# A change to a kernel

A Trainium2 kernel in raw Bass. Each change is traced through the code before it is run; then its result is given, and at the end why.

## The inputs

From the reference program:

~~~python
kernel_name = 'mk_audio_tower_d1_tok_audfeat1024_r4_d98b23'
~~~

The reference program's inputs, by name, type and shape:

~~~text
x: float32 [32, 750, 256]
L0_attn_Wq: float32 [256, 256]
L0_attn_Wk: float32 [256, 256]
L0_attn_Wv: float32 [256, 256]
L0_attn_Wb: float32 [256, 4]
L0_attn_conv_q_w: float32 [256, 4]
L0_attn_conv_k_w: float32 [256, 4]
L0_attn_conv_v_w: float32 [256, 4]
L0_attn_fir_short_w: float32 [4, 64, 3]
L0_attn_fir_long_w: float32 [4, 64, 63]
L0_attn_mlp_w1: float32 [288, 512]
L0_attn_mlp_b1: float32 [512]
L0_attn_mlp_w2: float32 [512, 16]
L0_attn_mlp_b2: float32 [16]
L0_attn_gate_log_temp: float32 [4]
L0_attn_o_norm_w: float32 [64]
L0_attn_Wo: float32 [256, 256]
L0_ffn_proj_w: float32 [6, 256]
L0_ffn_anchors: float32 [6, 6]
L0_ffn_routing_temp: float32 []
L0_ffn_w1: float32 [6, 256, 128]
L0_ffn_w2: float32 [6, 128, 256]
~~~

## The kernel

This version passes the check below. Parts that the changes do not touch are left out, as marked.

~~~python
from contextlib import ExitStack
import concourse.bass as bass
from concourse import mybir
F32 = mybir.dt.float32
ALU = mybir.AluOpType
ACT = mybir.ActivationFunctionType
AX = mybir.AxisListType
P = 128
D = 256
HALF = D // P
SEG, STEP = 256, 2
BLK = 3
T = BLK * P
NH, DH = 4, 64
# ... lines 15 to 32 left out
    def now(self, it, k=None):
        return self.sem, (it + self.primed) * self.per + (self.per if k is None else k)
    def before(self, it, back=1):
# ... lines 36 to 38 left out
def audio_tower(nc, x, w, out):
    NB = x.shape[0]
    NSYS = NB * NM * NQ // P
    with ExitStack() as ctx:
        def sem(name):
            return ctx.enter_context(nc.semaphore(name))
        def banks():
            return [c.enter_context(nc.psum_tensor(f"bank{n}", [P, 512], F32)) for n in range(8)]
# ... lines 47 to 60 left out
        def sb(name, shape):
            return ctx.enter_context(nc.sbuf_tensor(name, shape, F32))
# ... lines 63 to 93 left out
def first_phase(nc, x, w, shared, v_all):
    NB, dram, bank, ident, upper, expanded = (shared[k] for k in ("NB", "dram", "bank", "ident", "upper", "expanded"))
    with ExitStack() as c:
        def sb(name, shape):
            return c.enter_context(nc.sbuf_tensor(name, shape, F32))
# ... lines 99 to 102 left out
        loaded = c.enter_context(nc.semaphore("p1_weights"))
# ... lines 104 to 200 left out
        with nc.Block() as block:
# ... lines 202 to 212 left out
            def _(sp):
                for n, name in enumerate(("Wq", "Wk", "Wv")):
                    sp.dma_start(wqkv[:, :, n * D:(n + 1) * D],
                                 w[name].rearrange("(a p) n -> p a n", a=HALF)).then_inc(loaded, 16)
                    sp.dma_start(convw[:, n * HALF:(n + 1) * HALF, :],
                                 w[f"conv_{name[1]}_w"].rearrange("(a p) k -> p a k", a=HALF)).then_inc(loaded, 16)
                sp.wait_ge(started, 2)
                sp.dma_start(wb[:, :, 2 * NH:], w["Wb"].rearrange("(a p) n -> p a n", a=HALF)).then_inc(loaded, 16)
                sp.dma_start(firw[:, :, :], w["fir_short_w"].rearrange("(a g) v k -> (g v) a k", a=HALF)).then_inc(loaded, 16)
                sp.dma_start(flw[:, :, :], w["fir_long_w"].rearrange("(a g) v k -> (g v) a k", a=HALF)).then_inc(loaded, 16)
                sp.wait_ge(loaded, 16 * 9)
                sp.wait_ge(setup, 5)
                sp.dma_start(dram["taps"].rearrange("(a p) n -> p a n", a=HALF), flr[:, :, :]).then_inc(loaded, 16)
                sp.wait_ge(loaded, 16 * 10)
            @block.gpsimd
            def _(pool):
# ... lines 229 to 231 left out
                pool.wait_ge(loaded, 16 * 9)
# ... lines 233 to 694 left out
def third_phase_weights(nc, ctx):
    def sb(name, shape):
        return ctx.enter_context(nc.sbuf_tensor(name, shape, F32))
# ... lines 698 to 710 left out
    loaded = ctx.enter_context(nc.semaphore("p3_weights"))
    return dict(w1g=w1g, w1s=w1s, b1g=b1g, w2g=w2g, b2g=b2g, wo=wo, onw=onw, router=router, anchors=anchors,
                rclip=rclip, w1e=w1e, w2e=w2e, itemp=itemp, loaded=loaded)
def load_third_phase_weights(nc, sp, w, tail):
    def load(dst, src):
        sp.dma_start(dst, src).then_inc(tail["loaded"], 16)
# ... lines 717 to 733 left out
def second_phase(nc, shared, v_all):
# ... lines 735 to 737 left out
    with ExitStack() as c:
        def sb(name, shape):
            return c.enter_context(nc.sbuf_tensor(name, shape, F32))
# ... lines 741 to 832 left out
def third_phase(nc, w, out, shared, tail):
    NB, dram, bank, ident, upper = (shared[k] for k in ("NB", "dram", "bank", "ident", "upper"))
    with ExitStack() as c:
        def sb(name, shape):
            return c.enter_context(nc.sbuf_tensor(name, shape, F32))
# ... lines 838 to 841 left out
        loaded = tail["loaded"]
# ... lines 843 to 861 left out
        ta = sb("ta", [P, BLK * D])
# ... lines 863 to 925 left out
        fsw_ready, vw_ready = signal("fsw_ready"), signal("vw_ready")
# ... lines 927 to 954 left out
        with nc.Block() as block:
            @block.sync
            def _(sp):
# ... lines 958 to 965 left out
                sp.wait_ge(loaded, 16 * 20)
            @block.scalar
            def _(act):
                act.wait_ge(loaded, 16 * 20)
# ... lines 970 to 997 left out
        with nc.Block() as block:
# ... lines 999 to 1027 left out
            def _(pe):
# ... lines 1029 to 1044 left out
                def merge_a(n):
                    pe.wait_ge(loaded, 1)
# ... lines 1047 to 1053 left out
                def merge_b(n):
                    pe.wait_ge(loaded, 1)
# ... lines 1056 to 1058 left out
                            u22 = UF[f + SC:f + 2 * SC, m, f + SC:f + 2 * SC]
                            mm = pe.matmul(bank[f // DH][f:f + SC, m * SC:(m + 1) * SC],
                                           P1[f + SC:f + 2 * SC, m, :], u22, start=True, stop=True, skip_group_check=True)
                            if f == 0:
                                mm = pe.matmul(bank[0][SC:2 * SC, m * SC:(m + 1) * SC], u22, P1[SC:2 * SC, m, :],
                                               start=True, stop=True, skip_group_check=True)
                    mm.then_inc(u12_ready.sem, 1)
                def merge_c(n):
                    pe.wait_ge(loaded, 1)
                    pe.wait_ge(*u12_copied.now(n))
                    for m in range(NM):
                        mm = pe.matmul(bank[m // 6][DH:P, (m % 6) * DH:(m % 6 + 1) * DH],
                                       ATM[0:DH, m, P + DH:2 * P], TL[0:DH, m, :], start=True, stop=True, skip_group_check=True)
                    mm.then_inc(p1b_ready.sem, 1)
                def merge_d(n):
                    pe.wait_ge(loaded, 1)
                    pe.wait_ge(*p1b_copied.now(n))
                    for m in range(NM):
                        mm = pe.matmul(bank[m // 6][0:DH, (m % 6) * DH:(m % 6 + 1) * DH],
                                       P1B[DH:P, m, :], UF[DH:P, m, DH:P], start=True, stop=True, skip_group_check=True)
                    mm.then_inc(u12b_ready.sem, 1)
                def kb_state(n, s, b):
                    kbT = chans(pa[s], KBT)
                    cols = slice(b * P, (b + 1) * P)
                    pe.wait_ge(*s_copied.now(n, b))
                    pe.wait_ge(*d_ready.now(n, b))
                    for h in range(NH):
                        mm = pe.matmul(bank[h % 2][:, (h // 2) * DH:(h // 2 + 1) * DH],
                                       kbT[head_rows(h), h // 2, cols], S[head_rows(h), h // 2, :], start=True, stop=True)
                    mm.then_inc(r_ready.sem, 1)
                def q_state(n, s, b):
                    qT = chans(pa[s], QT)
                    cols = slice(b * P, (b + 1) * P)
                    pe.wait_ge(*r_copied.now(n, b))
                    for h in range(NH):
                        pe.matmul(bank[h % 2][:, P + (h // 2) * DH:P + (h // 2 + 1) * DH],
                                  qT[head_rows(h), h // 2, cols], S[head_rows(h), h // 2, :],
                                  start=(h < 2), stop=False, skip_group_check=True)
                def updates(n, b, e=None, k=None):
                    if b == 0:
                        pe.wait_ge(*u12b_copied.now(n))
                    if k is not None:
                        pe.wait_ge(*acc_done.now(e, BLK * k))
                    for h in range(NH):
                        mm = pe.matmul(bank[2][:, h * DH:(h + 1) * DH], UF[:, even_heads_first(b, h), :],
                                       R[:, h, :] if b else VB[:, h, :], start=True, stop=True)
                    mm.then_inc(w_ready.sem, 1)
                def state_update(n, s, b, e=None, k=None):
                    ktok = toks(pa[s], KTOK)
                    if k is not None:
                        pe.wait_ge(*he_ready.now(e, k + 1))
                    pe.wait_ge(*w_copied.now(n, b + 1))
                    for h in range(NH):
                        mm = pe.matmul(bank[6][head_rows(h), T + (h // 2) * DH:T + (h // 2 + 1) * DH],
                                       ktok[:, b, h * DH:(h + 1) * DH], W[:, h, :], start=True, stop=True)
                    mm.then_inc(s_ready.sem, 1)
                def outputs(n, b):
                    if b == 0:
                        pe.wait_ge(*u12b_copied.now(n))
                    pe.wait_ge(*w_copied.now(n, b + 1))
                    for h in range(NH):
                        mm = pe.matmul(bank[h % 2][:, P + (h // 2) * DH:P + (h // 2 + 1) * DH],
                                       ATM[:, even_heads_first(b, h), 0:P], W[:, h, :],
# ... lines 1122 to 1127 stand in the diff
                        mm = pe.transpose(bank[3][0:GATE_S, b * P:(b + 1) * P],
                                          SG[:, b, :, :, :].rearrange("p r m h -> p (r m h)"), ident[:, :])
                    mm.then_inc(sgT_ready.sem, 1)
                def gate_x(s, m):
                    for a in range(HALF):
                        pe.matmul(mlp_bank[m][:, 0:T], w1g[:, a, m * P:(m + 1) * P], chans(pb[s], XNT)[:, a, :], start=(a == 0), stop=False)
                def gate_s(m):
                    pe.matmul(mlp_bank[m][:, 0:T], w1s[:, m * P:(m + 1) * P], SGT[:, :], start=False, stop=True)\
                        .then_inc(mlp_ready.sem, 1)
                def gate_out(it):
                    pe.wait_ge(*g1_ready.now(it))
                    for m in range(MC):
                        mm = pe.matmul(bank[5][0:4 * NH, 0:T], w2g[:, m, :], GH[:, m, :], start=(m == 0), stop=(m == MC - 1))
                    mm.then_inc(lT_ready.sem, 1)
                def transpose_logits(it):
                    pe.wait_ge(loaded, 1)
                    pe.wait_ge(*lT_copied.now(it))
                    for b in range(BLK):
                        mm = pe.transpose(bank[4][:, b * 4 * NH:(b + 1) * 4 * NH], LT[:, b * P:(b + 1) * P], ident[0:4 * NH, 0:4 * NH])
                    mm.then_inc(logits_ready.sem, 1)
                def transpose_mixture(it, s):
                    pe.wait_ge(*on_ready.now(it))
                    for a in range(HALF):
                        for b in range(BLK):
                            m = b * NH + a * 2
                            mm = pe.transpose(bank[3 + a][:, b * P:(b + 1) * P],
                                              DL[s][:, m:m + 2, :].rearrange("p m d -> p (m d)"), ident[:, :])
                        mm.then_inc(onT_ready.sem, 1)
                def project_out(it):
                    pe.wait_ge(*onT0_copied.now(it))
                    pe.wait_ge(*onT1_copied.now(it))
                    for b in range(BLK):
                        for a in range(HALF):
                            mm = pe.matmul((bank[5], bank[3])[b // 2][:, (b % 2) * D:(b % 2 + 1) * D], ONT[:, a, b * P:(b + 1) * P],
                                           wo[:, a, :], start=(a == 0), stop=(a == HALF - 1))
                    mm.then_inc(wo_ready.sem, 1)
                def transpose_y(e):
                    pe.wait_ge(*y_ready.now(e))
                    for a in range(HALF):
                        for b in range(BLK):
                            mm = pe.transpose(bank[4 + a][:, b * P:(b + 1) * P],
                                              y[:, b * D + a * P:b * D + (a + 1) * P], ident[:, :])
                        mm.then_inc(yT_ready.sem, 1)
                def route(e):
                    pe.wait_ge(*yT0_copied.now(e))
                    pe.wait_ge(*yT1_copied.now(e))
                    for a in range(HALF):
                        mm = pe.matmul(bank[3][0:ND, 0:T], router[:, a, :], YT[:, a, :], start=(a == 0), stop=(a == HALF - 1))
                    mm.then_inc(z_ready.sem, 1)
                def transpose_q(e):
                    pe.wait_ge(loaded, 1)
                    pe.wait_ge(*acc_done.before(e))
                    pe.wait_ge(*q_ready.now(e))
                    for b in range(BLK):
                        mm = pe.transpose(bank[7][:, b * ND:(b + 1) * ND], qT_[:, b * P:(b + 1) * P], ident[0:ND, 0:ND])
                    mm.then_inc(qtok_ready.sem, 1)
                def hidden(e, k, n=None, b=None):
                    if b is not None:
                        pe.wait_ge(*s_copied.now(n, b + 1))
                    if k:
                        pe.wait_ge(*he_ready.now(e, k))
                    else:
                        pe.wait_ge(*he_ready.before(e))
# ... lines 1191 to 1198 left out
                        pe.wait_ge(*acc_done.now(e, BLK * k))
                    else:
                        pe.wait_ge(*route_step.now(e, 1))
                    for b in range(BLK):
                        mm = pe.matmul(expert_bank(b), HE[k % 2][:, b * P:(b + 1) * P], w2e[:, k, :], start=True, stop=True)
                    mm.then_inc(eo_ready.sem, 1)
                def body(n=None, it=None, e=None, s=0, npair=None, ipair=None):
                    o = 1 - s
                    have_n, have_it, have_e = n is not None, it is not None, e is not None
                    if have_n:
                        pe.wait_ge(*pa_loaded[o].now(npair))
                        products(n, o, 0)
                        products(n, o, 1)
                        products(n, o, 2)
                        products(n, o, 3)
                    if have_e:
                        transpose_y(e)
                    if have_n:
                        products(n, o, 4)
                        pe.wait_ge(*vb_ready.now(n))
                        products(n, o, 5)
                    if have_e:
                        route(e)
                        hidden(e, 0)
                    if have_it:
                        pe.wait_ge(*pb_loaded[s].now(ipair))
                        gate_x(s, 0)
                        gate_x(s, 1)
                        transpose_stats(it)
                    if have_e:
                        transpose_q(e)
                    if have_n:
                        merge_a(n)
                    if have_it:
                        pe.wait_ge(*sgT_copied.now(it))
                        gate_s(0)
                        gate_s(1)
                        gate_x(s, 2)
                        gate_s(2)
                    if have_n:
                        merge_b(n)
                    if have_it:
                        pe.wait_ge(*g1_ready.now(it, 1))
                        gate_x(s, 3)
                        gate_s(3)
                    if have_n:
                        merge_c(n)
                        merge_d(n)
                    if have_it:
                        gate_out(it)
                    for b in range(BLK):
                        k = 2 * b
                        if have_n:
                            if have_e and b:
                                updates(n, b, e, k)
                            else:
                                updates(n, b)
                        if have_it and b == 0:
                            transpose_logits(it)
                        if have_e:
                            hidden(e, k + 1)
                            if have_n:
# ... lines 1261 to 1274 stand in the diff
                            expert_out(e, k + 1)
                        if b < 2 and have_n:
                            kb_state(n, o, b + 1)
                        if b < 2 and have_e:
                            if have_n:
                                hidden(e, k + 2, n, b)
                            else:
                                hidden(e, k + 2)
                        if b < 2 and have_n:
                            q_state(n, o, b + 1)
                body(n=0, s=1, npair=0)
                body(n=1, it=0, s=0, npair=0, ipair=0)
                with pe.Fori(0, NB // 2 - 1) as i:
                    body(2 * i + 2, 2 * i + 1, 2 * i, 1, i + 1, i)
                    body(2 * i + 3, 2 * i + 2, 2 * i + 1, 0, i + 1, i + 1)
                body(it=NB - 1, e=NB - 2, s=1, ipair=NB // 2 - 1)
                body(e=NB - 1, s=0)
            @block.scalar
            def _(act):
                def copy(dst, src):
                    return act.activation(dst, src, ACT.Copy)
                def blocks(n, rows, width):
                    return bank[n][rows, 0:384].rearrange("p (m c) -> p m c", c=width)
                def copy_update(n, b):
                    act.wait_ge(*w_ready.now(n, b + 1))
                    if b == 0:
                        act.wait_ge(*o_ready.before(n))
                    else:
                        act.wait_ge(*o_ready.now(n, b))
                    copy(W[:, :, :].rearrange("p h d -> p (h d)"), bank[2][:, 0:D]).then_inc(w_copied.sem, 1)
                def gelu_gate(it, m):
                    act.wait_ge(*mlp_ready.now(it, m + 1))
                    act.activation(GH[:, m, :], mlp_bank[m][:, 0:T], ACT.Gelu, bias=b1g[:, m:m + 1]).then_inc(g1_ready.sem, 1)
                def gelu_expert(e, k):
                    act.wait_ge(*hid_ready.now(e, k + 1))
                    if k >= 2:
                        act.wait_ge(*eo_ready.now(e, k - 1))
                    else:
                        act.wait_ge(*eo_ready.before(e))
                    act.activation(HE[k % 2][:, :], bank[6][:, 0:T], ACT.Gelu_apprx_tanh).then_inc(he_ready.sem, 1)
                def body(n=None, it=None, e=None, s=0):
                    if e is not None:
                        act.wait_ge(*yT_ready.now(e, 1))
                        act.wait_ge(*hid_ready.before(e))
                        copy(YT[:, 0, :], bank[4][:, 0:T]).then_inc(yT0_copied.sem, 1)
                    if it is not None:
                        act.wait_ge(*vmax_ready.now(it))
                        act.activation(SG[:, :, :, 1, :].rearrange("p b r h -> p r b h"),
                                       st1[:, :, :].rearrange("p r (b h) -> p r b h", b=BLK), ACT.Sqrt).then_inc(std_ready.sem, 1)
                    if e is not None:
                        act.wait_ge(*z_ready.now(e))
                        act.wait_ge(*qtok_ready.before(e))
                        act.activation(qT_[:, :], bank[3][0:ND, 0:T], ACT.Tanh, scale=1.0 / 0.3)\
                            .then_inc(q_ready.sem, 1)
                        act.wait_ge(*lr_ready.now(e))
                        act.activation(ex[:, :, :], rank[:, :, :], ACT.Exp).then_inc(er_ready.sem, 1)
                    if it is not None:
                        act.wait_ge(*sgT_ready.now(it))
                        copy(SGT[:, :], bank[3][0:GATE_S, 0:T]).then_inc(sgT_copied.sem, 1)
                    if n is not None:
                        act.wait_ge(*p1_ready.now(n))
                        copy(P1[SC:2 * SC, :, :], blocks(0, slice(SC, 2 * SC), SC))
                        copy(P1[3 * SC:P, :, :], blocks(1, slice(3 * SC, P), SC)).then_inc(p1_copied.sem, 1)
                    if it is not None:
                        gelu_gate(it, 0)
                        gelu_gate(it, 1)
                        gelu_gate(it, 2)
                    if n is not None:
                        act.wait_ge(*u12_ready.now(n))
                        copy(UF[0:SC, :, SC:2 * SC], blocks(0, slice(0, SC), SC))
                        copy(TL[SC:2 * SC, :, 0:SC], blocks(0, slice(SC, 2 * SC), SC))
                        copy(UF[2 * SC:3 * SC, :, 3 * SC:P], blocks(1, slice(2 * SC, 3 * SC), SC)).then_inc(u12_copied.sem, 1)
                    if it is not None:
                        gelu_gate(it, 3)
                    if n is not None:
                        act.wait_ge(*p1b_ready.now(n))
                        copy(P1B[DH:P, 0:6, :], blocks(0, slice(DH, P), DH))
                        copy(P1B[DH:P, 6:NM, :], blocks(1, slice(DH, P), DH)).then_inc(p1b_copied.sem, 1)
                        act.wait_ge(*u12b_ready.now(n))
                        copy(UF[0:DH, 0:6, DH:P], blocks(0, slice(0, DH), DH))
                        copy(UF[0:DH, 6:NM, DH:P], blocks(1, slice(0, DH), DH)).then_inc(u12b_copied.sem, 1)
                    if it is not None:
                        act.wait_ge(*lT_ready.now(it))
                        act.wait_ge(*logits_ready.before(it))
                        copy(LT[:, :], bank[5][0:4 * NH, 0:T]).then_inc(lT_copied.sem, 1)
                    if e is not None:
                        gelu_expert(e, 0)
                    if n is not None:
                        copy_update(n, 0)
                    if it is not None:
                        act.wait_ge(*lg_ready.now(it))
                        act.activation(WT[:, :, :], L[:, :, :], ACT.Exp).then_inc(wexp_ready.sem, 1)
                    if e is not None:
                        gelu_expert(e, 1)
# ... lines 1369 to 1380 stand in the diff
                    if e is not None:
                        gelu_expert(e, 5)
                    if it is not None:
                        act.wait_ge(*onT_ready.now(it, 1))
                        copy(ONT[:, 0, :], bank[3][:, 0:T]).then_inc(onT0_copied.sem, 1)
                body(n=0, s=1)
                body(n=1, it=0, s=0)
                with act.Fori(0, NB // 2 - 1) as i:
                    body(2 * i + 2, 2 * i + 1, 2 * i, 1)
                    body(2 * i + 3, 2 * i + 2, 2 * i + 1, 0)
                body(it=NB - 1, e=NB - 2, s=1)
                body(e=NB - 1, s=0)
            @block.vector
            def _(dve):
                def mask(n, k):
                    e = (k % 2) * (NM // 2) + (k // 2) * 2
                    dve.wait_ge(*qk_ready.now(n, k + 1))
                    dve.tensor_tensor(ATM[:, e:e + 2, :], bank[k % 2][:, :].rearrange("p (m c) -> p m c", m=2),
                                      upper[:, :].unsqueeze(1).broadcast_to([P, 2, 2 * P]), ALU.mult).then_inc(masked.sem, 1)
                def transpose_diagonals(n):
                    dve.wait_ge(*uf_loaded.now(n))
                    dve.wait_ge(*p1b_copied.before(n))
                    dve.transpose(TL[0:SC, :, 0:SC], UF[0:SC, :, 0:SC])
                    dve.transpose(TL[SC:2 * SC, :, SC:2 * SC], UF[SC:2 * SC, :, SC:2 * SC])
                    dve.transpose(TL[2 * SC:3 * SC, :, 0:SC], UF[2 * SC:3 * SC, :, 2 * SC:3 * SC]).then_inc(tdiag_ready.sem, 1)
                def input_stats(n, s, pair):
                    dve.wait_ge(*pb_loaded[s].now(pair))
                    dve.wait_ge(*fl_loaded[s].now(pair))
                    for m in range(NM):
                        dve.bn_stats(ST[:, 0, m, :], heads(pb[s], FSF)[:, m, :])
                        dve.bn_stats(ST[:, 1, m, :], heads(fl[s], 0)[:, m, :])
                        dve.bn_stats(ST[:, 3, m, :], heads(pa[s], VTOK)[:, m, :])
                def remainder(n, b):
                    dve.wait_ge(*r_ready.now(n, b))
                    for odd in range(2):
                        r = dve.tensor_tensor(R[:, odd::2, :], VB[:, b * NH + odd:(b + 1) * NH:2, :],
                                              bank[odd][:, 0:2 * DH].rearrange("p (m d) -> p m d", m=2), ALU.subtract)
                    r.then_inc(r_copied.sem, 1)
                def state(n, b):
                    dve.wait_ge(*s_ready.now(n, b + 1))
                    new = bank[6][:, T:T + 2 * DH].rearrange("p (m d) -> p m d", m=2)
                    if b == 0:
                        dve.tensor_copy(S[:, :, :], new).then_inc(s_copied.sem, 1)
                    else:
                        dve.tensor_tensor(S[:, :, :], S[:, :, :], new, ALU.add).then_inc(s_copied.sem, 1)
                def delta_out(n, s, b):
                    rq = pa[s][:, RQ:RQ + NM].rearrange("p (b h) -> p b h", b=BLK)
                    dve.wait_ge(*o_ready.now(n, b + 1))
                    for odd in range(2):
                        d = dve.tensor_tensor(DL[s][:, b * NH + odd:(b + 1) * NH:2, :],
                                              bank[odd][:, P:P + 2 * DH].rearrange("p (m d) -> p m d", m=2),
                                              rq[:, b, odd::2].unsqueeze(2).broadcast_to([P, 2, DH]), ALU.mult)
                    d.then_inc(d_ready.sem, 1)
                def branch_statistics(n, s):
                    dve.wait_ge(*d_ready.now(n))
                    for m in range(NM):
                        ins = dve.bn_stats(ST[:, 2, m, :], DL[s][:, m, :])
                    ins.then_inc(branch_stats.sem, 1)
                    dve.wait_ge(*branch_stats.now(n))
                    dve.wait_ge(*sgT_ready.before(n))
                    dve.tensor_tensor(st1[:, :, :], ST[:, :, :, 1], ST[:, :, :, 4], ALU.add)
                    dve.tensor_tensor(st2[:, :, :], ST[:, :, :, 1], ST[:, :, :, 4], ALU.subtract)
                    dve.tensor_tensor(st3[:, :, :], ST[:, :, :, 2], ST[:, :, :, 5], ALU.add).then_inc(stat_step.sem, 1)
# ... lines 1444 to 1481 left out
                def mix_add(it, s, step, other):
                    dve.wait_ge(*mix_step.now(it, step))
                    dve.tensor_tensor(DL[s][:, :, :], DL[s][:, :, :], other, ALU.add).then_inc(mix_step.sem, 1)
                def mean_squares(it):
                    dve.wait_ge(*sq_ready.now(it))
                    dve.tensor_reduce(s12[:, :], ta[:, :].rearrange("p (m d) -> p m d", d=DH), AX.X, ALU.add).then_inc(ss_ready.sem, 1)
                    dve.wait_ge(*ss_ready.now(it))
                    dve.tensor_scalar(m12[:, :], s12[:, :], 1.0 / DH, 1e-5, ALU.mult, ALU.add).then_inc(ms_ready.sem, 1)
# ... lines 1490 to 1514 left out
                        dve.tensor_scalar(y[:, b * D:(b + 1) * D], HA[s][:, b, :], bmv[:, b, 0:1], br[:, b:b + 1],
                                          ALU.subtract, ALU.mult).then_inc(y_ready.sem, 1)
                def routing_logits(e):
                    dve.wait_ge(*qtok_ready.now(e))
                    q = bank[7][:, 0:BLK * ND].rearrange("p (b d) -> p b d", b=BLK)
                    dve.tensor_tensor(cmp[:, :, :, :], q.unsqueeze(2).broadcast_to([P, BLK, NE, ND]),
                                      anchors[:, :, :].unsqueeze(1).broadcast_to([P, BLK, NE, ND]), ALU.mult).then_inc(route_step.sem, 1)
                    dve.wait_ge(*route_step.now(e, 1))
                    dve.tensor_reduce(lg[:, :, :], cmp[:, :, :, :], AX.X, ALU.add).then_inc(route_step.sem, 1)
                    dve.wait_ge(*route_step.now(e, 2))
                    dve.tensor_scalar(we[:, :, :], lg[:, :, :], -float(ND), 0.5, ALU.add, ALU.mult).then_inc(route_step.sem, 1)
                    dve.wait_ge(*route_step.now(e, 3))
                    dve.tensor_scalar(lg[:, :, :], we[:, :, :], rclip[:, 0:1], None, ALU.mult).then_inc(route_step.sem, 1)
                    dve.wait_ge(*route_step.now(e, 4))
                    other = lg[:, :, :].unsqueeze(2).broadcast_to([P, BLK, NE, NE])
                    own = lg[:, :, :].unsqueeze(3).broadcast_to([P, BLK, NE, NE])
                    dve.tensor_tensor(cmp[:, :, :, :], other, own, ALU.is_gt)
                    dve.tensor_tensor(eqs[:, :, :, :], other, own, ALU.is_equal)
                    dve.tensor_reduce(me[:, :], lg[:, :, :], AX.X, ALU.max).then_inc(route_step.sem, 1)
                    dve.wait_ge(*route_step.now(e, 5))
                    dve.tensor_tensor(eqs[:, :, :, :], eqs[:, :, :, :], before_e[:, :, :].unsqueeze(1).broadcast_to([P, BLK, NE, NE]), ALU.mult)\
                        .then_inc(route_step.sem, 1)
                    dve.tensor_tensor(rank[:, :, :], lg[:, :, :], me[:, :].unsqueeze(2).broadcast_to([P, BLK, NE]), ALU.subtract)\
                        .then_inc(lr_ready.sem, 1)
                    dve.wait_ge(*route_step.now(e, 6))
                    dve.tensor_tensor(cmp[:, :, :, :], cmp[:, :, :, :], eqs[:, :, :, :], ALU.add).then_inc(route_step.sem, 1)
                    dve.wait_ge(*route_step.now(e, 7))
                    dve.tensor_reduce(we[:, :, :], cmp[:, :, :, :], AX.X, ALU.add).then_inc(route_step.sem, 1)
                    dve.wait_ge(*route_step.now(e, 8))
                    dve.tensor_scalar(lg[:, :, :], we[:, :, :], 1.5, None, ALU.is_lt).then_inc(route_step.sem, 1)
                def routing_weights(e):
                    dve.wait_ge(*er_ready.now(e))
                    dve.wait_ge(*route_step.now(e, 9))
                    dve.tensor_tensor(ex[:, :, :], ex[:, :, :], lg[:, :, :], ALU.mult).then_inc(we_step.sem, 1)
                    dve.wait_ge(*we_step.now(e, 1))
                    dve.tensor_reduce(se[:, :], ex[:, :, :], AX.X, ALU.add).then_inc(we_step.sem, 1)
                    dve.wait_ge(*we_step.now(e, 2))
                    dve.reciprocal(re[:, :], se[:, :]).then_inc(we_step.sem, 1)
                    dve.wait_ge(*we_step.now(e, 3))
                    dve.tensor_tensor(we[:, :, :], ex[:, :, :], re[:, :].unsqueeze(2).broadcast_to([P, BLK, NE]), ALU.mult)\
                        .then_inc(we_step.sem, 1)
                def add_expert(e, s, k):
                    if k == 0:
                        dve.wait_ge(*we_step.now(e, 4))
                    dve.wait_ge(*eo_ready.now(e, k + 1))
                    for b in range(BLK):
                        if k:
                            dve.wait_ge(*acc_done.now(e, BLK * (k - 1) + b + 1))
                        dve.scalar_tensor_tensor(out=HA[s][:, b, :], in0=expert_bank(b),
                                                 scalar=we[:, b, k:k + 1], in1=HA[s][:, b, :], op0=ALU.mult, op1=ALU.add)\
                            .then_inc(acc_done.sem, 1)
                def body(n=None, it=None, e=None, s=0, npair=None, more=True):
                    o = 1 - s
                    have_n, have_it, have_e = n is not None, it is not None, e is not None
                    if have_n:
                        mask(n, 2)
                    if have_e:
                        dve.wait_ge(*yT_ready.now(e, 2))
                        dve.tensor_copy(YT[:, 1, :], bank[5][:, 0:T]).then_inc(yT1_copied.sem, 1)
                    if have_n:
                        mask(n, 3)
                    if have_it:
                        branch_statistics(it, s)
# ... lines 1578 to 1588 stand in the diff
                    if have_it:
                        gate_logits(it)
                    if have_e:
                        add_expert(e, o, 0)
                    if have_n:
                        state(n, 0)
                        delta_out(n, o, 0)
                    if have_it:
                        gate_weights(it)
                        mix_own(it, s)
                    if have_n:
                        remainder(n, 1)
                    if have_e:
# ... lines 1602 to 1624 stand in the diff
                        normed_mixture(it, s)
                        dve.wait_ge(*onT_ready.now(it, 2))
                        dve.tensor_copy(ONT[:, 1, :], bank[4][:, 0:T]).then_inc(onT1_copied.sem, 1)
                    if have_n:
                        delta_out(n, o, 2)
                    if have_it:
                        residual(it, s)
                    if more:
                        mask(n + 1, 0)
                        mask(n + 1, 1)
                    if have_it:
                        second_norm(it, s)
                    if have_e:
                        add_expert(e, o, 5)
                mask(0, 0)
                mask(0, 1)
                body(n=0, s=1, npair=0)
                body(n=1, it=0, s=0, npair=0)
                with dve.Fori(0, NB // 2 - 2) as i:
                    body(2 * i + 2, 2 * i + 1, 2 * i, 1, i + 1)
                    body(2 * i + 3, 2 * i + 2, 2 * i + 1, 0, i + 1)
                body(NB - 2, NB - 3, NB - 4, 1, NB // 2 - 1)
                body(NB - 1, NB - 2, NB - 3, 0, NB // 2 - 1, more=False)
                body(it=NB - 1, e=NB - 2, s=1, more=False)
                body(e=NB - 1, s=0, more=False)
            @block.gpsimd
            def _(pool):
                def body(n=None, it=None, e=None, s=0, npair=None):
                    o = 1 - s
                    if n is not None:
                        pool.wait_ge(*pa_loaded[o].now(npair))
                        pool.wait_ge(*r_copied.before(n))
                        pool.tensor_tensor(VB[:, :, :], heads(pa[o], VTOK),
                                           pa[o][:, VBS:VBS + NM].unsqueeze(2).broadcast_to([P, NM, DH]), ALU.mult)\
                            .then_inc(vb_ready.sem, 1)
                    if it is not None:
                        pool.wait_ge(*wt_step.now(it))
                        pool.tensor_tensor(ta[:, :].rearrange("p (m d) -> p m d", d=DH), heads(pb[s], FSF),
                                           WT[:, :, 0:1].broadcast_to([P, NM, DH]), ALU.mult).then_inc(fsw_ready.sem, 1)
                        pool.tensor_tensor(tb[:, :].rearrange("p (m d) -> p m d", d=DH), heads(pa[s], VTOK),
                                           WT[:, :, 3:4].broadcast_to([P, NM, DH]), ALU.mult).then_inc(vw_ready.sem, 1)
                        pool.wait_ge(*ms_ready.now(it))
                        pool.tensor_tensor(r12[:, :], m12[:, :], minus_half[:, :], ALU.pow).then_inc(rr_ready.sem, 1)
                        pool.wait_ge(*veps_ready.now(it))
                        pool.tensor_tensor(br[:, :], bv[:, :], minus_half[:, 0:BLK], ALU.pow).then_inc(rstd_ready.sem, 1)
                body(n=0, s=1, npair=0)
                body(n=1, it=0, s=0, npair=0)
                with pool.Fori(0, NB // 2 - 1) as i:
                    body(2 * i + 2, 2 * i + 1, 2 * i, 1, i + 1)
                    body(2 * i + 3, 2 * i + 2, 2 * i + 1, 0, i + 1)
                body(it=NB - 1, e=NB - 2, s=1)
                body(e=NB - 1, s=0)
_ATTN = ["Wq", "Wk", "Wv", "Wb", "conv_q_w", "conv_k_w", "conv_v_w", "fir_short_w", "fir_long_w", "mlp_w1", "mlp_b1",
         "mlp_w2", "mlp_b2", "gate_log_temp", "o_norm_w", "Wo"]
_FFN = ["proj_w", "anchors", "routing_temp", "w1", "w2"]
def kernel(**inputs):
    import numpy as _np
    import concourse.bacc as _bacc
    from concourse import mybir as _mybir
    from concourse.bass_utils import run_bass_kernel_spmd as _run
    nc = _bacc.Bacc("TRN2", target_bir_lowering=False, num_devices=1)
    arrays = {}
    def give(name):
# ... lines 1688 to 1698 left out
~~~

## The check

Each version is built for the chip and then run in the instruction-level simulator with its race detector on. The run must end, and the outputs must be finite and agree with the reference within bounds. A version can fail by a data race, a semaphore race, a deadlock, NaN or inf, wrong values, a read of memory that it has not written, or a refusal by the build. The simulator fills memory that was never written with NaN and refuses most reads of bytes that still belong to an earlier tile. The race detector takes semaphore waits and drains, with what follows from them, as order. Queue order serves between TensorE's matmuls and transposes, except in the row-tile case below; on another engine it does not order a compute instruction's write after an earlier compute instruction's read, whatever the distance. It also counts as data races, when nothing orders them, two engines on one PSUM bank and 32-partition quadrant, reads included; two matmuls from different row tiles of one tiling mode into one bank and quadrant; and two Pool instructions in which different Q7 cores both read or both write the same 16 partitions, the cores being counted from each operand's start partition. A wait on an engine's compute instruction covers its earlier compute instructions. Most reads of SBUF or PSUM bytes last written under another tensor's name are refused, padding included.

## Change 1, to the kernel above

~~~diff
--- before.py
+++ after.py
@@ -1122,6 +1122,7 @@
                                        start=(b == 0 and h < 2), stop=True, skip_group_check=True)
                     mm.then_inc(o_ready.sem, 1)
                 def transpose_stats(it):
+                    pe.wait_ge(loaded, 1)
                     pe.wait_ge(*std_ready.now(it))
                     pe.wait_ge(*q_ready.before(it))
                     for b in range(BLK):
@@ -1261,14 +1262,14 @@
                                 expert_out(e, k, n, b)
                             else:
                                 expert_out(e, k)
-                        if b == 2 and have_it:
-                            transpose_mixture(it, s)
                         if have_n:
                             if b < 2 and have_e:
                                 state_update(n, o, b, e, k + 1)
                             elif b < 2:
                                 state_update(n, o, b)
                             outputs(n, b)
+                        if b == 2 and have_it:
+                            transpose_mixture(it, s)
                         if b == 2 and have_it:
                             project_out(it)
                         if have_e:
@@ -1369,12 +1370,11 @@
                         gelu_expert(e, 2)
                     if n is not None:
                         copy_update(n, 1)
-                    if e is not None:
-                        gelu_expert(e, 3)
                     if it is not None:
                         act.wait_ge(*mix_step.now(it))
                         act.activation(ta[:, :], DL[s][:, :, :].rearrange("p m d -> p (m d)"), ACT.Square).then_inc(sq_ready.sem, 1)
                     if e is not None:
+                        gelu_expert(e, 3)
                         gelu_expert(e, 4)
                     if n is not None:
                         copy_update(n, 2)
@@ -1578,11 +1578,10 @@
                     if have_n:
                         mask(n, 4)
                         mask(n, 5)
-                    if have_e:
-                        routing_logits(e)
                     if have_n:
                         transpose_diagonals(n)
                     if have_e:
+                        routing_logits(e)
                         routing_weights(e)
                     if have_n:
                         input_stats(n, o, npair)
@@ -1602,23 +1601,22 @@
                         add_expert(e, o, 1)
                     if have_it:
                         mix_add(it, s, 2, tc_[:, :, :])
+                        dve.wait_ge(*fsw_ready.now(it))
+                        mix_add(it, s, 3, ta[:, :].rearrange("p (m d) -> p m d", d=DH))
                     if have_e:
                         add_expert(e, o, 2)
                     if have_n:
                         state(n, 1)
-                        delta_out(n, o, 1)
-                    if have_it:
-                        dve.wait_ge(*fsw_ready.now(it))
-                        mix_add(it, s, 3, ta[:, :].rearrange("p (m d) -> p m d", d=DH))
-                    if have_n:
-                        remainder(n, 2)
                     if have_it:
                         dve.wait_ge(*vw_ready.now(it))
                         mix_add(it, s, 4, tb[:, :].rearrange("p (m d) -> p m d", d=DH))
+                    if have_n:
+                        delta_out(n, o, 1)
+                        remainder(n, 2)
+                    if have_it:
+                        mean_squares(it)
                     if have_e:
                         add_expert(e, o, 3)
-                    if have_it:
-                        mean_squares(it)
                     if have_e:
                         add_expert(e, o, 4)
                     if have_it:
~~~

### Trace

1. Hunks in order.
 - PE `transpose_stats` gains `pe.wait_ge(loaded, 1)`.
 - PE, b == 2: `transpose_mixture` (banks 3 and 4, `onT_ready`) moves behind `outputs(n, 2)` (banks 0 and 1, `o_ready`).
 - ACT: `gelu_expert(e, 3)` (bank 6 to HE[1], `he_ready`) moves behind the `ACT.Square` that waits for `mix_step`.
 - DVE: `routing_logits` moves behind `transpose_diagonals`.
 - DVE: mix step 3 moves ahead of `add_expert(e, o, 2)` and `state(n, 1)`. Mix step 4 goes ahead of `delta_out(n, o, 1)` and `remainder(n, 2)`. `mean_squares` goes ahead of `add_expert(e, o, 3)`.

2. Could `pe.wait_ge(loaded, 1)` race or hang? The earlier block waits for `16 * 20` = 320 on SP and ACT. The semaphore only rises in the printed lines, so a threshold of 1 is already met. It closes.

3. Does the later `transpose_mixture` upset a bank or a wait? Before it PE now runs `outputs(n, 2)`, which needs `w_copied.now(n, 3)`. ACT's `copy_update(n, 2)` gives that from `w_ready` 3 and `o_ready.now(n, 2)`, neither of which needs `onT_ready`. The outputs write banks 0 and 1, the transposes 3 and 4. ACT copies ONT after `copy_update(n, 2)`, so no cycle appears here. `expert_out(e, 4)` stays ahead of the transposes as before.

4. Does the later `routing_logits` starve anything that `transpose_diagonals(n)` needs? The latter waits for `uf_loaded.now(n)` and `p1b_copied.before(n)`. The second belongs to the previous item. The first comes from a DMA whose issuing lines are left out. `lr_ready` is only delayed, on the printed lines.

5. Can ACT still reach `gelu_expert(e, 3)`? Take the first loop trip: n=2, it=1, e=0. ACT now runs experts 0, 1, 2, with updates 0 and 1, then `act.wait_ge(*mix_step.now(it))`, the Square, and only then expert 3. `mix_add(it, s, 4, ...)` first waits for four increments and then makes the fifth. `now(it)` without k asks for a whole period. The `signal` constructor's line is left out, but the per-item increments reach at least five, and the item-based formula needs that period. The Square therefore waits for mix step 4, which is also the true data dependence for DL.

6. What stands in front of mix step 4 on DVE? The new order is step 2, step 3, `add_expert(e, o, 2)`, `state(n, 1)`, then `vw_ready` and step 4. `state(n, 1)` begins with `dve.wait_ge(*s_ready.now(n, b + 1))`, the second s_ready of item n. The Trainium skill's PSUM and VectorE pages describe VectorE as a strict FIFO queue, so step 4 cannot pass this wait.

7. Who gives that second `s_ready`? PE at b=1 has k=2. It calls `state_update(n, o, b, e, k + 1)`, so the parameter k is 3. Inside stands `pe.wait_ge(*he_ready.now(e, k + 1))`, that is `he_ready.now(e, 4)`. Each `gelu_expert` adds one, so the fourth increment of the item is `gelu_expert(e, 3)`. The wait keeps the bank 6 state matmul away from ACT's read of bank 6.

8. Could an earlier or other increment satisfy it? ACT gives experts 0, 1, 2 = three increments of this item, and the next is behind the Square. The cycle is: PE `state_update(2, ..)` at b=1 waits for ACT expert 3; ACT expert 3 is behind Square; Square waits for mix step 4 of item 1; step 4 is behind DVE `state(2, 1)`; that waits for the `s_ready` of the same PE block. In the old ACT order expert 3 preceded Square, which broke this cycle.

9. Does it bite before the loop? `body(n=1, it=0)` has no e, so `state_update` gets k=None and passes. The first body with all three meets it, on every schedule.

10. Remaining places. Step 3 needs `fsw_ready`, which Pool gives after `gate_weights`, earlier on DVE. `mean_squares` after Square is consistent with `sq_ready`. `add_expert(e, o, 3)` after it would need expert 3, which ACT issues directly after Square; no second cycle.

11. Weighing: the wait cycle of steps 5 to 8 is certain in the first full body. No printed access before it loses its ordering wait. The forecast is that the kernel stops with PE, ACT and DVE waiting on one another.

Verdict before the run: it deadlocks (chance of passing: 3 in 100).

### Result

The version deadlocked.

~~~text
DeadlockException: Deadlock detected!
simulate(): machine quiescent with 9 timeline(s) still parked — deadlock:
  Core 0: PE waits for ACT, ACT waits for DVE, DVE waits for PE.
  The program has branches, so an instruction said to be still to come may never run.
  Core 0: PE is stuck at I-4028 (EventSemaphore, just before kernel.py:1112): he_ready (Sem246) is 9 and must be >= 10. ACT I-4786 (Activation, kernel.py:1315) adds 1 on each pass of its loop, and ACT is stuck in that loop at I-4816; 23 more instructions would add to it.
  Core 0: ACT is stuck at I-4816 (Activation, kernel.py:1375): mix_step (Sem220) is 14 and must be >= 15. DVE I-5490 (TensorTensor, kernel.py:1478) adds 1 on each pass of its loop, and DVE is stuck in that loop at I-5541; 24 more instructions would add to it.
  Core 0: DVE is stuck at I-5541 (TensorTensor, kernel.py:1425): s_ready (Sem198) is 7 and must be >= 8. PE I-3972 (Matmult, kernel.py:1112) adds 1 on each pass of its loop, and PE is stuck in that loop at I-4028; 3 more instructions would add to it.
  Core 0: PL is stuck at I-6707 (TensorTensor, kernel.py:1665): ms_ready (Sem223) is 2 and must be >= 3. DVE I-5558 (TensorScalarPtr, kernel.py:1489) would add 1, but comes 9 instructions after I-5541, where DVE is stuck; 4 more instructions woul
~~~

## Trying a fix

Steps 5 to 8 found it: PE lacks he_ready 10 (expert 3), ACT's Square lacks mix_step 15, and DVE's state(n, 1) lacks s_ready 8. Mix step 4 must precede that wait; moving state(n, 1) behind it keeps every reordering of the change.

~~~diff
--- before.py
+++ after.py
@@ -1607,9 +1607,10 @@
                         add_expert(e, o, 2)
                     if have_n:
-                        state(n, 1)
+                        pass
                     if have_it:
                         dve.wait_ge(*vw_ready.now(it))
                         mix_add(it, s, 4, tb[:, :].rearrange("p (m d) -> p m d", d=DH))
                     if have_n:
+                        state(n, 1)
                         delta_out(n, o, 1)
                         remainder(n, 2)
~~~

Mix step 4 then needs only Pool and earlier DVE work, so Square, expert 3, the PE state matmul and state(n, 1) follow in turn. hidden(e, 4, n, 1) still waits for s_copied, which keeps bank 6 ordered. The remaining risk is a left-out wait, likely in expert_out, or a race that the deadlock hid; both look small. Chance of passing: 87 in 100.

The patched version passed the check.

The pass confirms that the ring is open and shows no fault behind it in this check; it was not run on a chip. The patch cures the fault, keeps each move, and leaves an empty `pass` branch. It gives up `state(n, 1)` ahead of mix step 4, so `s_copied` depends on `vw_ready`. "Mix step 4 must precede that wait" is too strong: expert 3 ahead of the Square also breaks the ring. The `expert_out` risk was a guess.

## Why change 1 failed

The deciding rule comes from the code: no wait may need an increment that stands behind itself around a ring of in-order queues. `state(n, 1)` preceded mix step 4 in the first kernel too; `gelu_expert(e, 3)` ahead of the Square protected it there. The Trainium skill's page on hangs names unsatisfiable semaphore waits as a cause, and its PSUM page gives ScalarE and VectorE strict FIFO queues and has matmuls start and complete in program order, so a chip would hang as well (not run).

The trace in hindsight. The forecast was right, and by the true cause. Steps 5 to 8 decided it, and step 9's first full body matches the message too.

One attribution is loose, in step 6: "PSUM and VectorE pages describe VectorE as a strict FIFO queue". The PSUM page has those words; the page on VectorE state says "one in-order queue". The finding stands.

Step 4 rested on left-out DMA lines, step 5 on the left-out `signal` line and step 10 partly on left-out gate code. The 15 required of `mix_step` settles step 5's period of five, with one primed period. The patched version keeps all the moves of the change and passes, which supports steps 2, 3, 4 and 10 for this check, though no run tested a hunk alone.

To carry over. When work on one in-order engine moves behind a wait on another engine, follow that wait back through everything queued ahead of its increment on each engine, in each combination of pipeline stages that the kernel runs, the full body included, and see whether it returns to the moved work.
